# A change to a kernel

A Trainium2 kernel in raw Bass. Each change is traced through the code before it is run; then its result is given, and at the end why.

## The inputs

From the reference program:

~~~python
kernel_name = 'mk_gnn_resnorm_d4_gnn_r8_2c6a7d'
~~~

The reference program's inputs, by name, type and shape:

~~~text
x: float32 [12500, 32]
src: int32 [400000]
dst: int32 [400000]
edge_attr_2: float32 [400000, 2]
edge_attr_3: float32 [400000, 3]
edge_attr_5: float32 [400000, 5]
edge_weight: float32 [400000]
edge_weight1: float32 [400000, 1]
L0_gnn_W: float32 [6, 8, 8]
L1_gnn_weight: float32 [4, 4, 32, 32]
L2_gnn_g: float32 [32, 96]
L2_gnn_mu: float32 [3, 2]
L2_gnn_sigma: float32 [3, 2]
L2_gnn_root: float32 [32, 32]
L2_gnn_bias: float32 [32]
L3_gnn_w1: float32 [1, 64]
L3_gnn_b1: float32 [64]
L3_gnn_w2: float32 [64, 384]
L3_gnn_b2: float32 [384]
~~~

## The kernel

This version passes the check below. Parts that the changes do not touch are left out, as marked.

~~~python
import concourse.bass as bass
from concourse import mybir
from contextlib import ExitStack
import math
F32 = mybir.dt.float32
I32 = mybir.dt.int32
U32 = mybir.dt.uint32
BF16 = mybir.dt.bfloat16
ALU = mybir.AluOpType
ACT = mybir.ActivationFunctionType
AX = mybir.AxisListType
N, E = 12500, 400000
P = 128
TP = E // P
NP, NJ = 125, 100
T = 25
# ... lines 17 to 45 left out
class Count:
    def __init__(self, h):
        self.h, self.n, self.i, self.per, self.first = h, 0, None, 0, 0
    def up(self, by=1):
        self.n += by
        return self.h
    def now(self):
        return self.n if self.i is None else self.i * self.per + self.n
    def enter(self, i, per):
        self.i, self.per, self.first = i, per, self.n
    def leave(self, times):
        assert self.n - self.first == self.per, (self.n - self.first, self.per)
        self.n, self.i = self.first + times * self.per, None
def gnn_kernel(nc, x, src, dst, ea2, ea3, ea5, ew, ew1, W0, W1, G2, MU, SG, ROOT, BIAS, w1, b1, w2, b2, out):
    ctx = ExitStack()
    with ctx:
        ctx.enter_context(nc.allow_non_contiguous_dma(reason="small strided loads of weights and block heads"))
        def sb(name, shape, dt=F32):
            return ctx.enter_context(nc.sbuf_tensor("s_" + name, shape, dt))
# ... lines 65 to 67 left out
        def sem(name):
            if name not in sems:
                sems[name] = ctx.enter_context(nc.semaphore("m_" + name))
            return sems[name]
        scan_d = dram("scan", [E, 32])
        T0_d = dram("t0", [N, 128])
# ... lines 74 to 85 left out
        agg = sb("agg", [P, NJ * 32])
# ... lines 87 to 99 left out
        ident = sb("ident", [P, P])
# ... lines 101 to 111 left out
        w2r = sb("w2r", [P, 384])
# ... lines 113 to 128 left out
        psall = ctx.enter_context(nc.psum_tensor("psall", [P, 4096], F32))
        ps = [psall[:, 512 * i:512 * i + 512] for i in range(8)]
        dv = Count(sem("dv"))
# ... lines 132 to 135 left out
        mk = {}
        barriers = {}
        def barrier(e, name):
# ... lines 139 to 141 left out
            e.sem_inc(idle2 if name == "sync" else idle, 1)
        def held(e):
            e.sem_inc(idle, 1)
# ... lines 145 to 148 left out
        r3 = lambda a: a[0:NP, :].rearrange("p (j c) -> p j c", c=32)
        bj = lambda a: a[0:NP, :].unsqueeze(2).to_broadcast([NP, NJ, 32])
        C5 = NB // P
        cv = Carve()
# ... lines 153 to 166 left out
        cv = Carve()
# ... lines 168 to 180 left out
        iop = ps[7][:, 256:381]
        iob = iop.unsqueeze(1).to_broadcast([P, 5, 125])
        R5s = psall[:, 0:640].rearrange("p (s b) -> p s b", s=5)[:, :, 0:125]
        cv = Carve(4000)
        swa, swi, spos = cv(TP), cv(TP, I32), cv(TP)
        cv = Carve()
# ... lines 187 to 196 left out
        cv = Carve()
# ... lines 198 to 216 left out
        S1.tv = ps[7][:, 0:4 * T]
        S1.cen = ps[7][:, 200:204]
        S1.mr = psall[:, 2048:2048 + 32 * (T + 1)]
        S1.mrv = S1.mr.rearrange("p (f t) -> p f t", f=32)
        QUADS = [(4 * g, 4) for g in range(6)] + [(24, 1)]
        cv = Carve()
# ... lines 223 to 234 left out
        for layer in range(3):
# ... lines 236 to 248 left out
            L.mr = psall[:, 2048:2048 + 32 * (T + 1)]
# ... lines 250 to 253 left out
            L.sit = [a[:, :, 1:T + 1].rearrange("p f t -> p t f") for a in L.siv]
# ... lines 255 to 258 left out
            def ptmp(n, L=L):
# ... lines 260 to 262 left out
                return ps[6][:, o:o + T * n].rearrange("p (t c) -> p t c", t=T)
# ... lines 264 to 273 left out
            elif layer == 2:
# ... lines 275 to 277 left out
        cv = Carve()
        L3 = Layer()
        L3.gb = [cv(T * 32).rearrange("p (t c) -> p t c", t=T) for _ in range(4)]
        L3.idx = [cv(T, U32) for _ in range(4)]
        L3.fr = [cv(T * 9) for _ in range(2)]
        L3.HS = [cv(P * T) for _ in range(2)]
        L3.ds = [cv(P * T) for _ in range(2)]
        L3.sif, L3.sof, L3.mrf = ([cv(32 * (T + 1)) for _ in range(2)] for _ in range(3))
# ... lines 286 to 300 stand in the diff
        def bm2(a, n):
            return a.unsqueeze(2).to_broadcast([P, a.shape[1], n, a.shape[2]])
        def tt(i, k):
            return i * (T * BODY) + k * T
        def after(e):
            e.wait_ge(dv.h, dv.now())
# ... lines 307 to 327 left out
        def vector_setup(e):
# ... lines 329 to 335 left out
            e.tensor_reduce(fef[:, :], q2[:, 0:TP], AX.X, ALU.add).then_inc(dv.up(), 1)
# ... lines 337 to 342 left out
            e.tensor_scalar(dg, ident[:, :], dstf[:, 0:1], None, ALU.mult).then_inc(dv.up(), 1)
# ... lines 344 to 346 left out
            e.tensor_scalar(mfix[:, :], ps[0][:, 0:P], dstf[:, TP - 1:TP], None, ALU.is_equal).then_inc(dv.up(), 1)
# ... lines 348 to 357 left out
            e.tensor_copy(hh[0:NP], ps[1][0:NP, 0:NJ]).then_inc(dv.up(), 1)
# ... lines 359 to 362 left out
            e.tensor_copy(pidf[0:NP, :], ps[2][0:NP, 0:1]).then_inc(dv.up(), 1)
# ... lines 364 to 376 left out
        def vector_ends(e):
# ... lines 378 to 382 left out
            for j in range(NJ):
# ... lines 384 to 387 left out
                e.tensor_reduce(icf[0:NP, j:j + 1], junk[0:NP, 0:BL], AX.X, ALU.add).then_inc(dv.up(), 1)
# ... lines 389 to 421 left out
            e.memset(w2r[64:128, :], 0.0).then_inc(dv.up(), 1)
            after(e)
            wr = w2r[0:65, :].rearrange("h (b u q v) -> h b u q v", b=3, u=8, q=2)
# ... lines 425 to 435 left out
        def vector_split_src(e):
# ... lines 437 to 444 left out
            e.memset(agg[:, 0:1724], 0.0).then_inc(dv.up(), 1)
            after(e)
            e.memset(agg[:, 0:924].rearrange("p (t c) -> p t c", c=33)[:, :, 32:33], -1.0).then_inc(dv.up(), 1)
        def onehot(e, n, sl):
            return e.tensor_tensor(O[sl], h5[:, :, bass.ds(n, 1)].to_broadcast([P, 5, 125]), iob, ALU.is_equal)
        def vector_starts(e):
            e.tensor_copy(hb_.rearrange("p (s b) -> p s b", s=5), R5s).then_inc(dv.up(), 1)
            after(e)
            e.tensor_reduce(tot, hv.rearrange("p s b -> p b s"), AX.X, ALU.add).then_inc(dv.up(), 1)
# ... lines 454 to 478 left out
            for b in range(0, 125, 25):
# ... lines 480 to 484 left out
                e.tensor_reduce(bst[0:NP, 0:27], big.rearrange("p (t b) -> p t b", t=27), AX.X, ALU.add).then_inc(dv.up(), 1)
# ... lines 486 to 492 left out
            e.tensor_scalar(lst[0:NP, 0:1], ps[6][0:NP, 0:1], -1.0, None, ALU.add).then_inc(dv.up(), 1)
            e.tensor_scalar(lst[0:NP, 1:2], ps[6][0:NP, 1:2], 0.0, float(5 * E), ALU.is_equal, ALU.mult).then_inc(dv.up(), 1)
            e.tensor_scalar(gof[0:NP, 3:4], ps[6][0:NP, 1:2], -1.0, ps[6][0:NP, 0:1], ALU.mult, ALU.add).then_inc(dv.up(), 1)
# ... lines 496 to 501 left out
            e.tensor_reduce(mean[0:NP, 0:1], gof[0:NP, 0:3], AX.X, ALU.add).then_inc(dv.up(), 1)
# ... lines 503 to 517 left out
        def vector_chunk1(e, c, i, k):
            s4, s2 = k % 4, k % 2
            n0 = dv.n
            def up(ins, name=None):
                ins.then_inc(dv.up(), 1)
                if name:
                    ST[name] = dv.n - n0
# ... lines 525 to 532 left out
            def outer(t0, t1, name):
                up(e.tensor_tensor(xb[:, t0:t1], so_[:, t0:t1].unsqueeze(2).to_broadcast([P, t1 - t0, 4, 32]),
                                   tv[:, t0:t1].unsqueeze(3).to_broadcast([P, t1 - t0, 4, 32]), ALU.mult), name)
# ... lines 536 to 538 left out
            def rank(q):
# ... lines 540 to 543 left out
                up(e.tensor_reduce(pq[:, 5 * q:5 * q + 5].unsqueeze(2), tm, AX.X, ALU.add))
            def mix(g):
                t0, n = QUADS[g]
                yb = (k + g) % 2
                y = ps[2 + yb][:, 0:128 * n].rearrange("p (t o a) -> p t o a", t=n, a=4)
                w = S1.yw[yb][:, 0:128 * n]
                e.wait_ge(sem("p1_y"), c * 7 + (g + 3))
                up(e.tensor_tensor(w.rearrange("p (t o a) -> p t o a", t=n, a=4), y,
                                   tu[:, t0:t0 + n].unsqueeze(2).to_broadcast([P, n, 32, 4]), ALU.mult), f"mx{g}")
                prev()
                up(e.tensor_reduce(pay[:, t0:t0 + n, 0:32], w.rearrange("p (t o a) -> p t o a", t=n, a=4), AX.X, ALU.add))
# ... lines 555 to 572 left out
            e.wait_ge(sem(f"sc{s4}"), (0 if i is None else i * 400) + (416 if k == 4 else 16))
# ... lines 574 to 597 left out
        def vector_spread(e):
# ... lines 599 to 605 left out
            with e.Fori(0, 31) as i:
# ... lines 607 to 620 left out
        def vector_sums2(e, c, i, k, b):
# ... lines 622 to 626 left out
            for j in range(5):
# ... lines 628 to 630 left out
                e.scalar_tensor_tensor(out=F1.row[s2][:, NJ * t:NJ * t + NJ], in0=so_far, scalar=F1.ms[s2][:, t:t + 1],
                                       in1=ps[(k + b) % 2][:, NJ * j:NJ * j + NJ], op0=ALU.mult, op1=ALU.add).then_inc(dv.up(), 1)
        def vector_chunk2(e, c, i, k):
            i_ = 0 if i is None else i
            vector_rows2(e, i_, k, 0)
            if i is None:
                e.wait_ge(dv.h, v2_rows(0, 0))
                e.sem_inc(dv.up(5), 5)
# ... lines 639 to 643 left out
        def vector_fold(e):
# ... lines 645 to 649 left out
            with e.Fori(0, NC1 // 4) as i:
# ... lines 651 to 653 left out
            e.sem_inc(dv.h, 1)
            vector_sums2(e, NC1 - 1, NC1 // 4 - 1, 4, 4)
            dv.n = v2_sum(NC1 - 1, 4)
        def vector_table2(e):
# ... lines 658 to 662 left out
            for g in range(25):
                for q in range(4):
# ... lines 665 to 667 left out
                    e.tensor_tensor(xrv, xrv, ps[n % 6][0:NP, 96:128], ALU.add).then_inc(dv.up(), 1)
                    mk["t2", n] = dv.n
        def vector_layer0(e, L, i, k):
# ... lines 671 to 677 left out
            S = L.sit[s2]
# ... lines 679 to 715 left out
            e.tensor_reduce(S[:, :, 8:32], w7.rearrange("p m t c -> p t c m"), AX.X, ALU.add).then_inc(dv.up(), 1)
            e.tensor_reduce(S[:, :, 0:8], w4, AX.X, ALU.add).then_inc(dv.up(), 1)
        def vector_directions(e, L, i, k):
# ... lines 719 to 727 left out
            e.tensor_reduce(n2, SQ, AX.X, ALU.add).then_inc(dv.up(), 1)
# ... lines 729 to 758 left out
        def vector_layer2(e, L, i, k):
# ... lines 760 to 772 left out
            e.tensor_reduce(GS, DV, AX.X, ALU.add).then_inc(dv.up(), 1)
            mk[2, "gs", k] = dv.n
            wv = L.work.rearrange("p (q c) -> p q c", c=32)
            e.wait_ge(sem("ac_gs"), i * 5 + k + 1)
            e.wait_ge(sem(f"g2_{s}"), nth3(i, k) * 400)
            e.tensor_tensor(
                wv, g0.rearrange("p t (q c) -> p (t q) c", c=32),
                L.GSP.rearrange("p t (q o) -> p (t q) o", o=1).to_broadcast([P, 3 * T, 32]), ALU.mult).then_inc(dv.up(), 1)
# ... lines 781 to 791 stand in the diff
            f_ = L3.gb[k % 4][:, :, 8:32].rearrange("p t (v j) -> p t v j", v=8)
            return e.tensor_tensor(L3.gp[j].rearrange("p (t c v) -> p t c v", t=T, c=3), f_[:, :, :, j].unsqueeze(2).to_broadcast([P, T, 3, 8]),
                                   frp[k % 2][:, :, :, j:j + 1].to_broadcast([P, T, 3, 8]), ALU.mult)
        def back3(e, k, q):
            Sv = L3.sums[k % 2][:, :, 8:32].rearrange("p t (c u) -> p t c u", c=3)
            return e.tensor_tensor(L3.bp[q].rearrange("p (t u o) -> p t u o", t=T, u=8), Sv[:, :, q].unsqueeze(3).to_broadcast([P, T, 8, 3]),
                                   frp[k % 2][:, :, q].unsqueeze(2).to_broadcast([P, T, 8, 3]), ALU.mult)
        def vector_chunk3(e, c, i, k, first=False, last=False):
            s2, p2 = k % 2, (k - 1) % 2
# ... lines 801 to 817 stand in the diff
                e.tensor_tensor(
                    pr[:, :, 256:512], Rg[:, :, 256:384].unsqueeze(2).to_broadcast([P, n, 2, 128]),
                    L3.GE[s2][:, t0:t0 + n].rearrange("p t a v -> p (t a) v").unsqueeze(2).to_broadcast([P, 2 * n, 8, 16]), ALU.mult).then_inc(dv.up(), 1)
# ... lines 821 to 899 stand in the diff
            for a in range(2):
                e.memset(L3.sof[a], 0.0).then_inc(dv.up(), 1)
                e.memset(L3.mr[a][:, :, 0:1], 0.0).then_inc(dv.up(), 1)
                e.memset(L3.HS[a][64:128], 0.0).then_inc(dv.up(), 1)
                after(e)
                e.memset(L3.HS[a][64:65], 1.0).then_inc(dv.up(), 1)
            after(e)
            barrier(e, "vector")
            e.wait_ge(sem("g3_0"), 400)
# ... lines 909 to 919 stand in the diff
            with e.Fori(0, 30) as i:
                for k in range(1, 5):
                    vector_chunk3(e, i * 4 + k, i, k)
            for k in range(1, 5):
                vector_chunk3(e, 120 + k, 30, k, last=k == 4)
            dv.n = mk["base3"] + 125 * PER3
            n = 0
            for name in BACK3:
                e.wait_ge(dv.h, mk["base3"] + 125 * PER3 + n)
                if AT3[name] - 1 > n:
                    e.sem_inc(dv.h, AT3[name] - 1 - n)
                vector_back3(e, 125, 125, name)
                n = AT3[name]
            dv.n = v3(125, "sc")
        vector_body = {0: vector_layer0, 2: vector_layer2}
        DV_CHUNK = {0: 27, 2: 25}
        def vector_edges(e, layer):
# ... lines 937 to 942 left out
            with e.Fori(0, IT) as i:
# ... lines 944 to 957 left out
        def vector_ends_of(e, layer):
            barrier(e, "vector")
            if layer != 1:
# ... lines 961 to 963 left out
                e.memset(agg[0:NP, :], 0.0).then_inc(dv.up(), 1)
                e.wait_ge(sem(f"pe_tail{layer}"), 1)
                e.wait_ge(sem(f"frow{layer}"), 16)
                e.tensor_tensor(frow[:, :], frow[:, :], ps[7][:, 0:32], ALU.add).then_inc(dv.up(), 1)
# ... lines 968 to 970 left out
            else:
                e.memset(agg[0:NP, :], 0.0).then_inc(dv.up(), 1)
# ... lines 973 to 975 left out
            if layer == 1:
                for r in range(3):
                    e.wait_ge(sem("ld_tail"), 16 * 3)
                    after(e)
                    e.scalar_tensor_tensor(out=agg[0:NP, :], in0=F1.tail[r][0:NP], scalar=cross[0:NP, r:r + 1], in1=agg[0:NP, :], op0=ALU.mult, op1=ALU.add).then_inc(dv.up(), 1)
                after(e)
                e.tensor_tensor(r3(xs), r3(xs), agg[0:NP, :].rearrange("p (c j) -> p j c", c=32), ALU.add).then_inc(dv.up(), 1)
            elif layer == 2:
                e.tensor_tensor(r3(agg), r3(agg), bj(rc), ALU.mult).then_inc(dv.up(), 1)
                after(e)
                e.tensor_tensor(xs[0:NP, :], agg[0:NP, :], xr[0:NP, 0:NJ * 32], ALU.add).then_inc(dv.up(), 1)
            else:
                e.tensor_tensor(xs[0:NP, :], xs[0:NP, :], agg[0:NP, :], ALU.add).then_inc(dv.up(), 1)
            after(e)
            e.tensor_reduce(mean[0:NP, :], r3(xs), AX.X, ALU.add).then_inc(dv.up(), 1)
# ... lines 991 to 993 left out
            e.tensor_tensor(r3(xs), r3(xs), bj(mean), ALU.subtract).then_inc(dv.up(), 1)
# ... lines 995 to 997 left out
            e.tensor_reduce(var[0:NP, :], r3(ta), AX.X, ALU.add).then_inc(dv.up(), 1)
# ... lines 999 to 1004 left out
            e.tensor_tensor(r3(xs), r3(xs), bj(sd), ALU.mult).then_inc(dv.up(), 1)
# ... lines 1006 to 1045 left out
        def scalar_table(e, layer):
            _, st, xT = tb[layer]
            w = 128 if layer == 0 else 96
            for g in range(25):
# ... lines 1050 to 1053 left out
                e.activation(xT[s], ps[6 + s][:, 0:NP], ACT.Copy).then_inc(sem(f"t{layer}_xT"), 1)
                for q in range(4):
# ... lines 1056 to 1059 left out
                    e.activation(st[s][0:NP, w * q:w * q + w], ps[n % 6][0:NP, 0:w], ACT.Copy).then_inc(sem(f"t{layer}_out"), 1)
        def scalar_chunk1(e, c, i, k):
            i_ = 0 if i is None else i
            s4, s2 = k % 4, k % 2
            e.wait_ge(sem(f"sc{s4}"), (0 if i is None else i * 400) + (416 if k == 4 else 16))
            e.activation(S1.pay[s4].rearrange("p (t c) -> p t c", c=33)[:, :, 32:33], lo[:, bass.ds(c * T, T)].unsqueeze(2), ACT.Copy).then_inc(sem("p1_lo"), 1)
            e.wait_ge(sem(f"inj1_{s4}"), nth4(i_, k) * 16)
            e.wait_ge(dv.h, v1(c - 1, "scan"))
            e.activation(S1.siv[s2][:, :, 1:T + 1].rearrange("p f t -> p t f"), S1.inj[s4].rearrange("p (t f) -> p t f", t=T), ACT.Copy)
            e.activation(S1.mrv[:, :, 1:T + 1], mask[:, bass.ds(c * T, T)].unsqueeze(1).to_broadcast([P, 32, T]), ACT.Copy).then_inc(sem("p1_si"), 1)
# ... lines 1070 to 1073 left out
            for d, o_ in ((1, S1.tv), (0, S1.tu)):
                e.activation(o_.rearrange("p (t m) -> p t m", t=T), te[:, :, d], ACT.Relu, scale=-1.0 / H3C, bias=ones[:, 0:1]).then_inc(sem("p1_b"), 1)
            for g, (t0, n) in enumerate(QUADS):
# ... lines 1077 to 1079 left out
                e.activation(S1.xT[xb][:, 0:128 * n], ps[6][:, 0:128 * n], ACT.Copy).then_inc(sem("p1_x"), 1)
        def scalar_spread(e):
            e.sem_inc(sem("p1_b"), 2)
            e.sem_inc(sem("p1_si"), 4)
            e.sem_inc(sem("p1_x"), 1)
            barrier(e, "scalar")
            e.wait_ge(sem("ld_wt1"), 64)
            e.activation(S1.wt.rearrange("p (o a) -> p o a", a=4), S1.wl.rearrange("p (a o) -> p o a", a=4), ACT.Copy).then_inc(sem("p1_w"), 1)
            scalar_chunk1(e, 0, None, 0)
            with e.Fori(0, 31) as i:
                for k in range(1, 5):
                    scalar_chunk1(e, i * 4 + k, i, k)
        def scalar_chunk2(e, c, i, k):
            s2 = k % 2
            e.wait_ge(dv.h, v2_sum(c - 2, 4))
            e.activation(F1.ms[s2], xr[:, bass.ds(c * T, T)], ACT.Copy).then_inc(sem("q_m"), 1)
            if i is not None:
                scalar_store2(e, c - 1, k - 1)
        def scalar_store2(e, c, k):
            e.wait_ge(dv.h, v2_sum(c, 4))
            e.sem_inc(idle2, 1)
            e.dma_start(fold_d.rearrange("(p t) n -> p (t n)", p=P)[:, bass.ds(c * (T * NJ), T * NJ)] if not isinstance(c, int) else
                        fold_d.rearrange("(p t) n -> p (t n)", p=P)[:, c * (T * NJ):(c + 1) * (T * NJ)], F1.row[k % 2]).then_inc(sem(f"rowd1_{k % 2}"), 16)
        def scalar_fold(e):
            for a in range(2):
                e.sem_inc(sem(f"rowd1_{a}"), 16)
            barrier(e, "scalar")
            scalar_chunk2(e, 0, None, 0)
            with e.Fori(0, NC1 // 4) as i:
# ... lines 1109 to 1112 left out
            e.wait_ge(sem("rowd1_1"), 16 * (NC1 // 2 + 1))
        def scalar_layer2(e, L, i, k):
            per = mk[2, "per"]
            e.wait_ge(dv.h, i * per + mk[2, "n2", k])
            e.activation(L.n2, L.n2, ACT.Sqrt).then_inc(sem("ac_n2"), 1)
            e.wait_ge(dv.h, i * per + mk[2, "gs", k])
            e.activation(L.GSP, L.GS, ACT.Exp, scale=-0.5).then_inc(sem("ac_gs"), 1)
# ... lines 1120 to 1141 stand in the diff
            e.wait_ge(sem(f"rowd3_{p2}"), nth2(i, k - 1) * 16)
            e.activation(L3.row[p2].rearrange("p (t f) -> p t f", t=T), L3.so[p2][:, :, 1:T + 1].rearrange("p f t -> p t f"), ACT.Copy).then_inc(sem("rowc3"), 1)
            e.wait_ge(sem("rowc3"), c + 2)
            at = (c - 1) * (T * 32)
            e.dma_start(scan_d.rearrange("(p t) f -> p (t f)", p=P)[:, at:at + T * 32] if isinstance(c, int) else
                        scan_d.rearrange("(p t) f -> p (t f)", p=P)[:, bass.ds(at, T * 32)], L3.row[p2]).then_inc(sem(f"rowd3_{p2}"), 16)
        def scalar_chunk3(e, c, i, k, first=False, last=False):
            if not first:
                scalar_part3(e, c, k)
# ... lines 1151 to 1172 stand in the diff
                    scalar_chunk3(e, i * 4 + k, i, k)
# ... lines 1174 to 1179 stand in the diff
        def scalar_edges(e, layer):
            L = layers[layer]
            barrier(e, "scalar")
            per = mk[layer, "per"]
            e.sem_inc(sem(f"rowc{layer}"), 2)
            for k in range(2):
                e.sem_inc(sem(f"rowd{layer}_{k}"), 16)
            with e.Fori(0, IT) as i:
                for k in range(BODY):
                    s2 = k % 2
                    e.wait_ge(dv.h, i * per + mk[layer, "scan", k - 1] if k else (i - 1) * per + mk[layer, "scan", BODY - 1])
                    e.activation(L.mrv[:, :, 1:T + 1], mask[:, bass.ds(tt(i, k), T)].unsqueeze(1).to_broadcast([P, 32, T]), ACT.Copy).then_inc(sem(f"am{layer}"), 1)
# ... lines 1192 to 1195 left out
                    e.activation(L.row[s2].rearrange("p (t f) -> p t f", t=T), L.sov[s2][:, :, 1:T + 1].rearrange("p f t -> p t f"), ACT.Copy).then_inc(sem(f"rowc{layer}"), 1)
# ... lines 1197 to 1227 left out
        def tensor_setup(e):
            e.wait_ge(dv.h, mk["dg"])
            e.matmul(ps[0][:, 0:P], ones[:, :], dg, start=True, stop=True).then_inc(sem("pe_setup"), 1)
            e.wait_ge(dv.h, mk["heads"])
            for c in range(C5):
                m = e.matmul(ps[1][0:NP, 0:NJ], ohh[:, c], ohl[:, c], start=c == 0, stop=c == C5 - 1)
            m.then_inc(sem("pe_setup"), 1)
            e.wait_ge(dv.h, mk["hcum"])
            e.matmul(ps[2][0:NP, 0:1], tri[0:NP, 0:NP], hcum[0:NP, NJ - 1:NJ], start=True, stop=True).then_inc(sem("pe_setup"), 1)
        def tensor_table(e, layer):
            wt, _, xT = tb[layer]
            e.wait_ge(sem(f"ld_wt{layer}"), 16 * 3)
            for g in range(25):
# ... lines 1241 to 1243 left out
                e.transpose(ps[6 + s][:, 0:NP], xs[0:NP, 128 * g:128 * g + 128], ident[0:NP, 0:NP]).then_inc(sem(f"t{layer}_tr"), 1)
                e.wait_ge(sem(f"t{layer}_xT"), g + 1)
                for q in range(4):
# ... lines 1247 to 1252 left out
                    e.matmul(ps[n % 6][0:NP, 0:128], xT[s][32 * q:32 * q + 32], wt[32 * q:32 * q + 32], start=True, stop=True).then_inc(sem(f"t{layer}_mm"), 1)
        def both(e, lhsT, rhs, start):
            e.matmul(R5s[:, 0:4], lhsT, rhs[:, 0:4], start=start, stop=True, skip_group_check=True)
            return e.matmul(R5s[:, 4], lhsT, rhs[:, 4], start=start, stop=True, skip_group_check=True)
        def tensor_starts(e):
# ... lines 1258 to 1260 left out
            e.matmul(ps[6][0:125, 0:1], cum[0:1, :], ones[0:1, 0:1], start=True, stop=True).then_inc(sem("pe_til"), 1)
            e.matmul(ps[6][0:125, 1:2], tls[0:1, :], ones[0:1, 0:1], start=True, stop=True).then_inc(sem("pe_til"), 1)
        def tensor_chunk1(e, c, k):
            def turn(g):
                t0, n = QUADS[g]
                e.wait_ge(dv.h, v1(c, "oA" if t0 < 12 else "oB"))
                e.wait_ge(sem("p1_x"), c * 7 + (g + 1))
                for t in range(n):
                    m = e.transpose(ps[6][:, 128 * t:128 * t + 128], S1.xb[:, 128 * (t0 + t):128 * (t0 + t) + 128], ident[:, :])
                m.then_inc(sem("p1_t"), 1)
            def weigh(g):
                t0, n = QUADS[g]
# ... lines 1273 to 1275 left out
                for t in range(n):
                    m = e.matmul(ps[2 + yb][:, 128 * t:128 * t + 128], S1.xT[yb][:, 128 * t:128 * t + 128], S1.wt, start=True, stop=True)
# ... lines 1278 to 1297 left out
        def tensor_spread(e):
            e.sem_inc(sem("p1_t"), 7)
            e.sem_inc(sem("p1_y"), 2)
# ... lines 1301 to 1303 left out
            with e.Fori(0, 31) as i:
# ... lines 1305 to 1310 left out
        def tensor_chunk2(e, c, k):
            s2 = k % 2
            for b in range(5):
                e.wait_ge(dv.h, v2_rows(c, b))
                for j in range(5):
                    for g in range(4):
                        m = e.matmul(ps[(k + b) % 2][32 * g:32 * g + 32, NJ * j:NJ * j + NJ], F1.rowv[s2][:, g, 5 * b + j, 0:32],
                                     F1.OHv[(k + b) % 2][:, g, j], start=True, stop=True)
                m.then_inc(sem("q_y"), 1)
        def tensor_fold(e):
            e.sem_inc(sem("q_y"), 10)
            barrier(e, "tensor")
            tensor_chunk2(e, 0, 0)
# ... lines 1324 to 1343 stand in the diff
                both(e, ones[0:1, :], zr[0:1].rearrange("p (a b) -> p a b", a=5)[:, :, 0:125], True).then_inc(sem("cnt_pe"), 5)
            barrier(e, "tensor")
            if layer == 0:
                with e.Fori(0, IT) as i:
                    for k in range(BODY):
                        tensor_layer0(e, L, i, k)
        def tensor_ends_of(e, layer):
            barrier(e, "tensor")
            if layer != 1:
                e.wait_ge(dv.h, mk[layer, "tails"])
                e.matmul(ps[7][:, 0:32], mfix[:, :], tails[:, :], start=True, stop=True).then_inc(sem(f"pe_tail{layer}"), 1)
# ... lines 1355 to 1378 left out
        def gpsimd_setup(e):
# ... lines 1380 to 1383 left out
            e.memset(ident[:, :], 0.0).then_inc(sem("po_setup"), 1)
            e.wait_ge(sem("po_setup"), 5)
            e.affine_select(out=ident[:, :], in_=ident[:, :], compare_op=ALU.not_equal, fill=1.0,
# ... lines 1387 to 1396 left out
        def gpsimd_chunk1(e, c, i, k):
# ... lines 1398 to 1402 left out
            for t in range(T):
                e.indirect_dma_start(
                    pay_d, bass.IndirectOffsetOnAxis(ap=S1.adr[s4][:, t:t + 1], axis=0), S1.pay[s4][:, 33 * t:33 * t + 33], None).then_inc(sem(f"sc{s4}"), 16)
        def gpsimd_spread(e):
            for s in range(4):
                e.indirect_dma_start(
                    S1.pay[s][:, 0:32], None, scan_d, bass.IndirectOffsetOnAxis(ap=fe[:, 0:1], axis=0)).then_inc(sem(f"sc{s}"), 16)
            barrier(e, "gpsimd")
            gpsimd_chunk1(e, 0, None, 0)
            with e.Fori(0, 31) as i:
                for k in range(1, 5):
                    gpsimd_chunk1(e, i * 4 + k, i, k)
            for s in range(4):
                e.wait_ge(sem(f"sc{s}"), (32 if s == 0 else 31) * 400 + 16)
            held(e)
        def gpsimd_chunk3(e, c, i, k):
# ... lines 1419 to 1421 left out
            e.wait_ge(dv.h, v3(c - 4, "mA0"))
# ... lines 1423 to 1426 left out
        def gpsimd_edges3(e):
            barrier(e, "gpsimd")
            gpsimd_chunk3(e, 0, 0, 0)
            with e.Fori(0, 31) as i:
                for k in range(1, 5):
                    gpsimd_chunk3(e, i * 4 + k, i, k)
        def gpsimd_edges(e, layer):
            L = layers[layer]
            barrier(e, "gpsimd")
            with e.Fori(0, IT) as i:
# ... lines 1437 to 1447 left out
        def gpsimd_ends_of(e, layer):
# ... lines 1449 to 1458 left out
            if layer == 1:
                for f in range(32):
                    e.indirect_dma_start(
                        agg[0:NP, NJ * f:NJ * f + NJ], None, fold_d,
                        bass.IndirectOffsetOnAxis(ap=endb[0:NP, f:f + 1], axis=0), bounds_check=P * Q1 - 1, oob_is_err=False).then_inc(sem("ng1"), 16)
                return
            for j in range(NJ):
                e.indirect_dma_start(
                    agg[0:NP, 32 * j:32 * j + 32], None, scan_d,
# ... lines 1468 to 1534 left out
        def sync_chunk1(e, c, k):
            s4 = k % 4
            e.wait_ge(sem("p1_si"), c + 1)
            e.sem_inc(idle2, 1)
            e.dma_start(S1.inj[s4], inj_d[0:E, :].rearrange("(p t) f -> p (t f)", p=P)[:, bass.ds(c * (32 * T), 32 * T)]).then_inc(sem(f"inj1_{s4}"), 16)
            e.wait_ge(dv.h, v1(c - 4, "tent"))
            e.sem_inc(idle2, 1)
            e.dma_start(S1.at[s4], ea2.rearrange("(p t) d -> p (t d)", p=P)[:, bass.ds(c * (2 * T), 2 * T)]).then_inc(sem(f"at1_{s4}"), 16)
        def sync_spread(e):
# ... lines 1544 to 1547 left out
            with e.Fori(0, 31) as i:
# ... lines 1549 to 1551 left out
        def sync_chunk2(e, c, k):
            s2 = k % 2
            e.wait_ge(sem("q_y"), c * 5 + 5)
            e.sem_inc(idle2, 1)
            e.dma_start(F1.rows[s2].rearrange("p (g w) -> p g w", g=4),
                        pay_d.rearrange("(p g q) c -> p g (q c)", p=P, g=4)[:, :, bass.ds(c * (33 * T), 33 * T)]).then_inc(sem(f"ro1_{s2}"), 16)
        def sync_fold(e):
            barrier(e, "sync")
            sync_chunk2(e, 0, 0)
            with e.Fori(0, NC1 // 4) as i:
                for k in range(1, 5):
                    sync_chunk2(e, i * 4 + k, k)
        def sync_rows3(e, c, i, k):
            s = k % 4
            e.wait_ge(dv.h, v3(c - 4, "mA0"))
            e.sem_inc(idle2, 1)
# ... lines 1568 to 1572 left out
        def sync_edges3(e):
# ... lines 1574 to 1577 left out
            with e.Fori(0, 31) as i:
                for k in range(1, 5):
# ... lines 1580 to 1582 left out
                    e.sem_inc(idle2, 1)
                    e.wait_ge(sem("ac_h"), c)
                    e.sem_inc(idle2, 1)
# ... lines 1586 to 1588 left out
        def sync_edges(e, layer):
            L = layers[layer]
            barrier(e, "sync")
            if layer == 2:
                for k in range(3):
                    e.sem_inc(sem(f"yst{k}"), 16)
            with e.Fori(0, IT) as i:
                for k in range(BODY):
# ... lines 1597 to 1600 left out
                    e.sem_inc(idle2, 1)
                    e.dma_start(L.idx[s].bitcast(I32), src_v[:, bass.ds(tt(i, k), T)]).then_inc(sem(f"ix{layer}_{s}"), 16)
                    if layer == 0:
                        for o, w_, a_ in ((0, 1, ew1), (1, 3, ea3), (4, 5, ea5)):
                            e.dma_start(L.at[s][:, o * T:(o + w_) * T], a_.rearrange("(p t) d -> p (t d)", p=P)[:, bass.ds(tt(i, k) * w_, T * w_)]).then_inc(sem(f"at0_{s}"), 16)
                        e.dma_start(pay_d.rearrange("(p t) c -> p (t c)", p=P)[:, bass.ds(i * 4356 + k * 858, 924 if k == 4 else 858)], agg[:, 0:924 if k == 4 else 858]).then_inc(sem("fill_p"), 16)
                        e.dma_start(inj_d[0:E, :].rearrange("(p t) f -> p (t f)", p=P)[:, bass.ds(tt(i, k) * 32, 800)], agg[:, 924:1724]).then_inc(sem("fill_z"), 16)
                    elif layer == 2:
                        e.dma_start(L.at[s], ea2.rearrange("(p t) d -> p (t d)", p=P)[:, bass.ds(tt(i, k) * 2, T * 2)]).then_inc(sem(f"at2_{s}"), 16)
                        e.wait_ge(dv.h, (i - ago) * per + mk[2, "Rn", b_])
                        e.sem_inc(idle2, 1)
                        e.dma_start(L.dirs[s], ea3.rearrange("(p t) d -> p (t d)", p=P)[:, bass.ds(tt(i, k) * 3, T * 3)]).then_inc(sem(f"dr2_{s}"), 16)
                    if layer == 2:
                        e.wait_ge(dv.h, i * per + mk[2, "Y", k])
                        e.sem_inc(idle2, 1)
# ... lines 1616 to 1619 left out
            if layer == 2:
                e.dma_start(Y_d[:, TP * 9:(TP + T) * 9], L.YS[1]).then_inc(sem("yst1"), 16)
                for k, last in ((0, 3), (1, 4), (2, 2)):
                    e.wait_ge(sem(f"yst{k}"), nth3(IT - 1, last) * 16 + (32 if k == 1 else 16))
# ... lines 1624 to 1698 left out
~~~

## The check

Each version is built for the chip and then run in the instruction-level simulator with its race detector on. The run must end, and the outputs must be finite and agree with the reference within bounds. A version can fail by a data race, a semaphore race, a deadlock, NaN or inf, wrong values, a read of memory that it has not written, or a refusal by the build. The simulator fills memory that was never written with NaN and refuses most reads of bytes that still belong to an earlier tile.

## Change 1, to the kernel above

~~~diff
--- before.py
+++ after.py
@@ -286,15 +286,19 @@
         L3.si, L3.so, L3.mr = ([a.rearrange("p (f t) -> p f t", f=32) for a in b] for b in (L3.sif, L3.sof, L3.mrf))
         L3.sit = [a[:, :, 1:T + 1].rearrange("p f t -> p t f") for a in L3.si]
         L3.row = [cv(32 * T) for _ in range(2)]
-        L3.prod = [cv(3 * 512).rearrange("p (t c) -> p t c", t=3) for _ in range(3)]
+        L3.prod = [cv(3 * 512).rearrange("p (t c) -> p t c", t=3) for _ in range(2)]
+        L3.prodP = agg[:, 0:3072].rearrange("p (t c) -> p t c", t=6)
         L3.sums = [cv(T * 32).rearrange("p (t c) -> p t c", t=T) for _ in range(2)]
         L3.G = [cv(T * 16).rearrange("p (t c) -> p t c", t=T) for _ in range(2)]
         L3.GE = [cv(T * 32).rearrange("p (t a c) -> p t a c", t=T, a=2) for _ in range(2)]
         L3.gp = [cv(T * 24) for _ in range(3)]
         L3.bp = [ta[:, T * 24 * a:T * 24 * (a + 1)] for a in range(3)]
-        L3.gv = L3.gp[1].rearrange("p (t c v) -> p t c v", t=T, c=3)
-        GROUPS = [(3 * g, 3) for g in range(8)] + [(24, 1)]
-        BANK = [3 * (g % 2) for g in range(8)] + [6]
+        GROUPS = [(5 * (g // 2) + 3 * (g % 2), 3 - g % 2) for g in range(10)]
+        BANK = [3 * (g % 2) for g in range(10)]
+        ONPE = (0, 2)
+        ONDVE = [g for g in range(10) if g not in ONPE]
+        L3.rot = psall[:, 2560:2560 + T * 24]
+        L3.vs = ps[6][:, 96:288]
         frp = [ps[7][:, 225 * a:225 * a + 225].rearrange("p (t c j) -> p t c j", t=T, c=3) for a in range(2)]
         def b3(a, n):
             return a.unsqueeze(3).to_broadcast([P, a.shape[1], a.shape[2], n])
@@ -781,11 +785,11 @@
             mk[2, "g", k] = dv.n
             after(e)
             e.tensor_reduce(L.sit[s2], L.work.rearrange("p (t q c) -> p t c q", t=T, q=3), AX.X, ALU.add).then_inc(dv.up(), 1)
-        ORDER = ("mA0 mB0 mA1 mB1 r0 bk0 mA2 mB2 r1 bk1 mA3 mB3 r2 bk2 ba mA4 mB4 r3 ca bs mA5 mB5 r4 sc al0 al1 "
-                 "mA6 mB6 r5 al2 aa mA7 mB7 r6 ag mA8 mB8 r7 r8").split()
+        ORDER = ("mA0 mB0 mA1 mB1 bk0 mA2 mB2 r1 bk1 mA3 mB3 bk2 mA4 mB4 r3 mA5 mB5 r4 al0 mA6 mB6 r5 ca sc al1 "
+                 "mA7 mB7 r6 al2 mA8 mB8 r7 mA9 mB9 r8 r9").split()
         PER3 = len(ORDER)
         AT3 = {name: n + 1 for n, name in enumerate(ORDER)}
-        BACK3, NEXT3 = ("bk0", "bk1", "bk2", "ba", "ca", "bs", "sc"), ("al0", "al1", "al2", "aa", "ag")
+        BACK3 = ("bk0", "bk1", "bk2", "ca", "sc")
         def v3(c, name):
             return c * PER3 + (mk["base3"] + AT3[name])
         def along3(e, k, j):
@@ -801,17 +805,22 @@
             R = psall[:, :].rearrange("p (b c) -> p b c", c=512)
             done = lambda name: e.wait_ge(dv.h, v3(c, name))
             done_before = lambda name: e.wait_ge(dv.h, v3(c - 1, name))
-            def skip(names):
-                done_before(ORDER[-1]) if names[0] == ORDER[0] else done(ORDER[AT3[names[0]] - 2])
-                e.sem_inc(dv.up(len(names)), len(names))
+            def skip(name):
+                done(ORDER[AT3[name] - 2])
+                e.sem_inc(dv.up(1), 1)
+            def prod(g):
+                return L3.prodP[:, 3 * ONPE.index(g):3 * ONPE.index(g) + 3] if g in ONPE else L3.prod[ONDVE.index(g) % 2][:, 0:GROUPS[g][1]]
             def mul(g):
                 t0, n = GROUPS[g]
                 Rg = R[:, BANK[g]:BANK[g] + n]
-                pr = L3.prod[g % 3][:, 0:n]
+                pr = prod(g)
                 if g == 0:
                     e.wait_ge(sem("ac_G"), c + 1)
-                e.wait_ge(sem("pe_r"), c * 25 + (t0 + n + 50))
-                done(f"r{g - 3}") if g > 2 else done_before(f"r{g + 6}")
+                    e.wait_ge(sem("pe_v"), c + 1)
+                e.wait_ge(sem("pe_r"), c * 10 + (g + 21))
+                if g in ONDVE:
+                    m = ONDVE.index(g)
+                    done(f"r{ONDVE[m - 2]}") if m > 1 else done_before(f"r{ONDVE[m + 6]}")
                 e.tensor_tensor(
                     pr[:, :, 0:256].rearrange("p t (b v) -> p t b v", v=16), Rg[:, :, 0:256].rearrange("p t (b v) -> p t b v", v=16),
                     L3.G[s2][:, t0:t0 + n].unsqueeze(2).to_broadcast([P, n, 16, 16]), ALU.mult).then_inc(dv.up(), 1)
@@ -821,79 +830,64 @@
             def red(g):
                 t0, n = GROUPS[g]
                 done(f"mB{g}")
-                if g == 0:
-                    e.wait_ge(sem("ac_0"), c)
+                if g == ONDVE[0]:
+                    e.wait_ge(sem("ac_B"), c + 1)
                 e.tensor_reduce(L3.sums[s2][:, t0:t0 + n].rearrange("p t c -> p (t c)"),
-                                L3.prod[g % 3][:, 0:n].rearrange("p t (b v) -> p (t b) v", v=16), AX.X, ALU.add).then_inc(dv.up(), 1)
+                                prod(g).rearrange("p t (b v) -> p (t b) v", v=16), AX.X, ALU.add).then_inc(dv.up(), 1)
             def along(j):
+                if last:
+                    skip(f"al{j}")
+                    return
                 if j == 0:
                     e.wait_ge(sem(f"g3_{(k + 1) % 4}"), nth4(i, k + 1) * 400)
                     e.wait_ge(sem("ac_M"), c + 2)
-                    done_before("ag")
+                    e.wait_ge(sem("pe_a"), c + 1)
                 along3(e, k + 1, j).then_inc(dv.up(), 1)
-            if first:
-                back_ = lambda *names: skip(names)
-            else:
-                back_ = lambda *names: [vector_back3(e, c, k, n) for n in names]
+            def back(name):
+                if first:
+                    skip(name)
+                else:
+                    vector_back3(e, c, k, name)
             mul(0)
             mul(1)
-            red(0)
-            back_("bk0")
+            back("bk0")
             mul(2)
             red(1)
-            back_("bk1")
+            back("bk1")
             mul(3)
-            red(2)
-            back_("bk2", "ba")
+            back("bk2")
             mul(4)
             red(3)
-            back_("ca", "bs")
             mul(5)
             red(4)
-            back_("sc")
-            if last:
-                skip(("al0", "al1"))
-            else:
-                along(0)
-                along(1)
+            along(0)
             mul(6)
             red(5)
-            if last:
-                skip(("al2", "aa"))
-            else:
-                along(2)
-                done("al1")
-                e.tensor_tensor(L3.gp[0], L3.gp[0], L3.gp[1], ALU.add).then_inc(dv.up(), 1)
+            back("ca")
+            back("sc")
+            along(1)
             mul(7)
             red(6)
-            if last:
-                skip(("ag",))
-            else:
-                done("aa")
-                e.wait_ge(sem("ac_G"), c + 1)
-                e.tensor_tensor(L3.gv, L3.gp[0].rearrange("p (t c v) -> p t c v", t=T, c=3),
-                                L3.gp[2].rearrange("p (t c v) -> p t c v", t=T, c=3), ALU.add).then_inc(dv.up(), 1)
+            along(2)
             mul(8)
             red(7)
+            mul(9)
             red(8)
+            red(9)
         def vector_back3(e, c, k, name):
             s2, p2 = k % 2, (k - 1) % 2
             if name in ("bk0", "bk1", "bk2"):
                 if name == "bk0":
-                    e.wait_ge(dv.h, v3(c - 1, "r8"))
+                    e.wait_ge(dv.h, v3(c - 1, "r9"))
+                    e.wait_ge(sem("ac_V"), c + 1)
+                    e.wait_ge(sem("pe_b"), c + 1)
                 back3(e, k - 1, int(name[2])).then_inc(dv.up(), 1)
-            elif name == "ba":
-                e.wait_ge(dv.h, v3(c, "bk1"))
-                e.tensor_tensor(L3.bp[0], L3.bp[0], L3.bp[1], ALU.add).then_inc(dv.up(), 1)
             elif name == "ca":
+                e.wait_ge(dv.h, v3(c - 1, "sc"))
                 e.tensor_copy(L3.si[p2][:, :, 0:1], L3.so[s2][:, :, T:T + 1]).then_inc(dv.up(), 1)
-            elif name == "bs":
-                e.wait_ge(dv.h, v3(c, "ba"))
-                bp = [a.rearrange("p (t u o) -> p t u o", t=T, u=8) for a in L3.bp]
-                e.tensor_tensor(L3.sit[p2][:, :, 8:32].rearrange("p t (u o) -> p t u o", u=8), bp[0], bp[2], ALU.add).then_inc(dv.up(), 1)
             else:
-                e.wait_ge(dv.h, v3(c, "bs"))
-                e.wait_ge(sem("ac_0"), c)
+                e.wait_ge(dv.h, v3(c, "ca"))
+                e.wait_ge(sem("ac_B"), c + 2)
                 e.wait_ge(sem("rowc3"), c)
                 e.tensor_tensor_scan(L3.sof[p2], L3.mrf[p2], L3.sif[p2], 0.0, ALU.mult, ALU.add).then_inc(dv.up(), 1)
         def vector_edges3(e):
@@ -909,11 +903,6 @@
             e.wait_ge(sem("ac_M"), 1)
             for j in range(3):
                 along3(e, 0, j).then_inc(dv.up(), 1)
-            after(e)
-            e.tensor_tensor(L3.gp[0], L3.gp[0], L3.gp[1], ALU.add).then_inc(dv.up(), 1)
-            after(e)
-            e.tensor_tensor(L3.gv, L3.gp[0].rearrange("p (t c v) -> p t c v", t=T, c=3),
-                            L3.gp[2].rearrange("p (t c v) -> p t c v", t=T, c=3), ALU.add).then_inc(dv.up(), 1)
             mk["base3"] = dv.n
             vector_chunk3(e, 0, 0, 0, first=True)
             assert dv.n == mk["base3"] + PER3
@@ -1120,22 +1109,32 @@
         def scalar_hidden3(e, i, k, c):
             s2 = k % 2
             e.wait_ge(sem(f"ds3_{s2}"), nth2(i, k) * 16)
-            e.wait_ge(sem("pe_r"), c * 25 + 25)
+            e.wait_ge(sem("pe_r"), c * 10 + 10)
             e.activation(L3.HS[s2][0:64], L3.ds[s2][0:64], ACT.Relu, scale=w1c[:, 0:1], bias=w1c[:, 1:2]).then_inc(sem("ac_h"), 1)
         def scalar_frames3(e, i, k):
             s2 = k % 2
             e.wait_ge(sem(f"fr3_{s2}"), nth2(i, k) * 16)
             e.activation(ps[7][:, 225 * s2:225 * s2 + 225], L3.fr[s2], ACT.Copy).then_inc(sem("ac_M"), 1)
-        def scalar_split3(e, k):
+        def scalar_split3(e, c, k):
             G, GE = L3.G[k % 2], L3.GE[k % 2]
+            gv = L3.rot.rearrange("p (t c v) -> p t c v", t=T, c=3)
+            e.wait_ge(sem("pe_a"), c + 1)
             e.activation(G[:, :, 0:8], L3.gb[k % 4][:, :, 0:8], ACT.Copy)
-            e.activation(G[:, :, 8:16], L3.gv[:, :, 0], ACT.Copy)
-            e.activation(GE[:, :, 0, 0:8], L3.gv[:, :, 2], ACT.Copy, scale=-1.0)
-            e.activation(GE[:, :, 1, 0:8], L3.gv[:, :, 1], ACT.Copy)
-            e.activation(GE[:, :, :, 8:16], L3.gv[:, :, 1:3], ACT.Copy).then_inc(sem("ac_G"), 1)
+            e.activation(G[:, :, 8:16], gv[:, :, 0], ACT.Copy)
+            e.activation(GE[:, :, 0, 0:8], gv[:, :, 2], ACT.Copy, scale=-1.0)
+            e.activation(GE[:, :, 1, 0:8], gv[:, :, 1], ACT.Copy)
+            e.activation(GE[:, :, :, 8:16], gv[:, :, 1:3], ACT.Copy).then_inc(sem("ac_G"), 1)
         def scalar_part3(e, c, k):
-            e.wait_ge(dv.h, v3(c - 1, "r8"))
-            e.activation(L3.sit[(k - 1) % 2][:, :, 0:8], L3.sums[(k - 1) % 2][:, :, 0:8], ACT.Copy).then_inc(sem("ac_0"), 1)
+            e.wait_ge(dv.h, v3(c - 1, "r9"))
+            e.wait_ge(sem("ac_V"), c + 1)
+            e.activation(L3.sit[(k - 1) % 2][:, :, 0:8], L3.sums[(k - 1) % 2][:, :, 0:8], ACT.Copy)
+        def scalar_vectors3(e, c, k):
+            e.wait_ge(sem("pe_b"), c + 2)
+            e.activation(L3.sit[(k - 1) % 2][:, :, 8:32], L3.rot.rearrange("p (t f) -> p t f", t=T), ACT.Copy).then_inc(sem("ac_B"), 1)
+        def scalar_sums3(e, c, k):
+            e.wait_ge(sem("pe_v"), c + 2)
+            e.activation(L3.sums[k % 2][:, 0:10].rearrange("p (a b) c -> p a (b c)", a=2)[:, :, 0:96],
+                         L3.vs.rearrange("p (a w) -> p a w", a=2), ACT.Copy).then_inc(sem("ac_V"), 1)
         def scalar_row3(e, c, i, k):
             p2 = (k - 1) % 2
             e.wait_ge(dv.h, v3(c, "sc"))
@@ -1151,22 +1150,26 @@
             e.activation(L3.mr[k % 2][:, :, 1:T + 1], mask[:, bass.ds(c * T, T)].unsqueeze(1).to_broadcast([P, 32, T]), ACT.Copy)
             if not last:
                 scalar_hidden3(e, i, k + 1, c + 1)
+            if not first:
+                scalar_vectors3(e, c, k)
+            if not last:
                 e.wait_ge(dv.h, v3(c, "bk2"))
                 scalar_frames3(e, i, k + 1)
             if not first:
                 scalar_row3(e, c, i, k)
+            scalar_sums3(e, c, k)
             if not last:
-                e.wait_ge(dv.h, v3(c, "ag"))
-                scalar_split3(e, k + 1)
+                scalar_split3(e, c + 1, k + 1)
         def scalar_edges3(e):
             barrier(e, "scalar")
             e.sem_inc(sem("rowc3"), 2)
+            e.sem_inc(sem("ac_B"), 2)
+            e.sem_inc(sem("ac_V"), 1)
             for a in range(2):
                 e.sem_inc(sem(f"rowd3_{a}"), 16)
             scalar_frames3(e, 0, 0)
             scalar_hidden3(e, 0, 0, 0)
-            e.wait_ge(dv.h, mk["base3"])
-            scalar_split3(e, 0)
+            scalar_split3(e, 0, 0)
             scalar_chunk3(e, 0, 0, 0, first=True)
             with e.Fori(0, 30) as i:
                 for k in range(1, 5):
@@ -1174,6 +1177,7 @@
             for k in range(1, 5):
                 scalar_chunk3(e, 120 + k, 30, k, last=k == 4)
             scalar_part3(e, 125, 125)
+            scalar_vectors3(e, 125, 125)
             scalar_row3(e, 125, 31, 1)
             e.wait_ge(sem("rowd3_0"), 16 * (63 + 1))
             e.wait_ge(sem("rowd3_1"), 16 * (62 + 1))
@@ -1324,20 +1328,83 @@
             with e.Fori(0, NC1 // 4) as i:
                 for k in range(1, 5):
                     tensor_chunk2(e, i * 4 + k, k)
-        def tensor_chunk3(e, c, k):
-            e.wait_ge(sem("ac_h"), c + 1)
+        def tensor_turn3(e, buf, j, name):
+            for a, b in ((0, 512), (512, T * 24)):
+                m = e.matmul(L3.rot[:, a:b], ident[:, :], buf[j][:, a:b], start=j == 0, stop=j == 2, skip_group_check=True)
+            if j == 2:
+                m.then_inc(sem(name), 1)
+        def tensor_chunk3(e, c, k, first=False, last=False):
             hv_ = L3.HS[k % 2].rearrange("h (p t) -> h p t", p=P)
-            for g, (t0, n) in enumerate(GROUPS):
-                e.wait_ge(dv.h, v3(c - 1, "mB8") if g == 8 else v3(c, f"mB{g - 2}") if g > 1 else v3(c - 1, f"mB{g + 6}"))
+            def radial(g):
+                t0, n = GROUPS[g]
+                if g == 0:
+                    e.wait_ge(sem("ac_h"), c + 1)
+                e.wait_ge(dv.h, v3(c, f"mB{g - 2}") if g > 1 else v3(c - 1, f"mB{g + 8}"))
                 for t in range(n):
-                    e.matmul(ps[BANK[g] + t][:, 0:384], hv_[:, :, t0 + t], w2r[:, :], start=True, stop=True).then_inc(sem("pe_r"), 1)
+                    m = e.matmul(ps[BANK[g] + t][:, 0:384], hv_[:, :, t0 + t], w2r[:, :], start=True, stop=True)
+                m.then_inc(sem("pe_r"), 1)
+            def back(q):
+                if first:
+                    return
+                if q == 0:
+                    e.wait_ge(sem("ac_G"), c + 1)
+                e.wait_ge(dv.h, v3(c, f"bk{q}"))
+                tensor_turn3(e, L3.bp, q, "pe_b")
+            def along(j):
+                if last:
+                    return
+                if j == 0:
+                    e.wait_ge(sem("ac_B"), c + 2)
+                    e.wait_ge(sem("ac_V"), c + 2)
+                e.wait_ge(dv.h, v3(c, f"al{j}"))
+                tensor_turn3(e, L3.gp, j, "pe_a")
+            def over_v(part):
+                if part == 0:
+                    e.wait_ge(dv.h, v3(c, "mB2"))
+                    e.wait_ge(sem("ac_V"), c + 1)
+                    e.wait_ge(sem("ac_B"), c + 2)
+                for v in range(4 * part, 4 * part + 4):
+                    m = e.matmul(L3.vs.rearrange("p (t b) -> p t b", t=6), ident[:, :], L3.prodP.rearrange("p t (b v) -> p t b v", v=16)[:, :, :, v],
+                                 start=v == 0, stop=v == 15, skip_group_check=True)
+                if part == 3:
+                    m.then_inc(sem("pe_v"), 1)
+            radial(0)
+            radial(1)
+            radial(2)
+            back(0)
+            radial(3)
+            radial(4)
+            back(1)
+            radial(5)
+            back(2)
+            radial(6)
+            over_v(0)
+            over_v(1)
+            radial(7)
+            over_v(2)
+            over_v(3)
+            radial(8)
+            along(0)
+            along(1)
+            radial(9)
+            along(2)
         def tensor_edges3(e):
-            e.sem_inc(sem("pe_r"), 50)
+            e.sem_inc(sem("pe_r"), 20)
+            e.sem_inc(sem("pe_b"), 2)
+            e.sem_inc(sem("pe_v"), 1)
             barrier(e, "tensor")
-            tensor_chunk3(e, 0, 0)
-            with e.Fori(0, 31) as i:
+            for j in range(3):
+                e.wait_ge(dv.h, mk["base3"] - 2 + j)
+                tensor_turn3(e, L3.gp, j, "pe_a")
+            tensor_chunk3(e, 0, 0, first=True)
+            with e.Fori(0, 30) as i:
                 for k in range(1, 5):
                     tensor_chunk3(e, i * 4 + k, k)
+            for k in range(1, 5):
+                tensor_chunk3(e, 120 + k, k, last=k == 4)
+            for q in range(3):
+                e.wait_ge(dv.h, v3(125, f"bk{q}"))
+                tensor_turn3(e, L3.bp, q, "pe_b")
         def tensor_edges(e, layer):
             L = layers[layer]
             if layer == 0:
~~~

### Trace

1. Hunks in order.
 - Layout: `L3.prod` goes from three slots to two. New `L3.prodP` sits in `agg[:, 0:3072]`. Ten groups of 3 and 2 edges use banks 0-2 and 3-4. `L3.rot` is psall 2560:3160 (bank 5 and bank 6 columns 0:88) and `L3.vs` is bank 6 columns 96:288.
 - `ORDER`, `BACK3` and the waits of `vector_chunk3` change, and the reductions of groups 0 and 2 leave VectorE.
 - `vector_back3` loses `ba` and `bs`. The prologue loses its two adds.
 - ScalarE: `ac_0` goes. `ac_B`, `ac_V`, `scalar_vectors3` and `scalar_sums3` come, and the split reads `rot`.
 - TensorE: identity matmuls with `pe_b`, `pe_a`, `pe_v`; `pe_r` counts groups; the last four chunks are peeled.

2. Does `ORDER` match issue order? The calls give mul0, mul1, bk0, mul2, r1, bk1, mul3, bk2, mul4, r3, mul5, r4, al0, mul6, r5, ca, sc, al1, mul7, r6, al2, mul8, r7, mul9, r8, r9. The string is the same, with 20+8+3+2+3 = 36 entries. Skips: bk0 waits for mB1, al0 for r4, al1 for sc, al2 for r6, each the preceding entry. In the epilogue bk0 has place 5, so 4 is added first; bk1 9, bk2 12, ca 23, sc 24 follow the same way.

3. Groups: t0 = 0,3,5,8,...,20,23 with n = 3,2 alternating, 25 edges in all. `radial(g)` waits for mB{g-2}, or for mB8 and mB9 of the chunk before, which are the last readers of the same banks. `pe_r`: start 20, after group g of chunk c it is 10c+21+g, which is what `mul` awaits. `scalar_hidden3` for chunk c+1 awaits 10c+20, meaning every radial of chunk c-1 has read the shared HS slot.

4. Product slots: `ONDVE` = 1,3,4,5,6,7,8,9. g=1 awaits the previous r8 (index 6, slot 0) and g=3 the previous r9 (slot 1). g=4 awaits r1, g=5 r3, g=6 r4, g=7 r5, g=8 r6, g=9 r7, and each of these is issued earlier. For `prodP`, `mul(0)` awaits `pe_v` at c+1. It starts at 1, and over_v of c-1 brings it to c+1. The PE reads of `agg` are therefore finished before the overwrite.

5. Is `agg` live here? `vector_ends_of` does `e.memset(agg[0:NP, :], 0.0)` after its barrier before gathering, so no value must survive the edge phase. The layer 0 fill DMAs read it in an earlier phase; the barrier body is left out. mA and mB write all 512 columns of each of six edges on 128 partitions before over_v waits for mB2. No unwritten partition enters the contraction with the identity.

6. Shapes: over_v moves [P, 6, 32] with step 16 into 192 fp32 columns inside bank 6, v=0 starting and v=15 stopping. The copy takes `sums[:, 0:10]` as two blocks of 160, first 96 each: edges 0-2 and 5-7, exactly groups 0 and 2. `tensor_turn3` splits 600 columns at 512, so each matmul stays in one bank. fp32 operands and the fp32 PSUM output are legal. The layouts (t c v) and (t u o) match the old destinations.

7. Bank 6 holds two accumulations. Can one start clear the other's bits? The Trainium skill's PSUM page states that a first matmul clears the bits of the whole bank in its quadrants. PE order is back 0..2 (closed after radial 5), then over_v 0..3, then along 0..2. No two groups are open together, and cleared bits leave data intact. Radials between them use banks 0-4 only.

8. Can ScalarE read bank 6 while TensorE writes it?
 - `back(0)` at c awaits `ac_G` c+1, the split of c, which lies after sums3 of c-1 on ScalarE.
 - over_v at c awaits `ac_B` c+2 (start 2, one per chunk from c=1, so vectors3 of c) and `ac_V` c+1 (sums3 of c-1).
 - `along(0)` awaits `ac_V` c+2, sums3 of c.
 - At c=0 back is absent, so over_v could meet split(0). It awaits mB2, and `mul(0)` awaited `ac_G` 1, so it is ordered.
 - The epilogue back has no ScalarE wait of its own, but awaits bk0 of 125, which awaits `ac_V` 126, that is sums3(124).

 Each pairing is ordered through its own semaphore chain.

9. Bank 7: frames(c+1) is written after bk2(c). al0(c) waits for `ac_M` c+2, and the next bk reads come later on VectorE. The epilogue has no frame write. No collision arises.

10. `sums`: bk0(c) awaits r9 of c-1 and `ac_V` c+1. r1(c) awaits `ac_B` c+1; that vectors3(c-1) follows part3(c-1) in ScalarE's FIFO, so the old scalar columns were read. sums3(c) follows `pe_v` c+2, hence mB2(c), hence bk of c-1, the last VectorE readers of that slot. ScalarE and VectorE write disjoint edges.

11. `bp` and `gp`: bk0(c) awaits `pe_b` c+1, which starts at 2 and is c+1 after back of c-1. al0(c) awaits `pe_a` c+1, prologue 1 plus c. The prologue PE waits base3-2, base3-1, base3, one for each along. vectors3(c) needs `pe_b` c+2; at 125 that is 127 = 2+124+1. split(c+1) awaits `pe_a` c+2, which implies al2(c), after mB9(c-1), so the G slot is free. Gather reuse of `gb` at mA0(c-4) is ordered through `ac_G`.

12. Scan: sc awaits ca and `ac_B` c+2, covering part3 and vectors3, since part3 precedes on ScalarE. The mask buffer `mr` was written in chunk c-1. ca awaits sc of c-1 and reads `so[s2]`, its output. In chunk 1 it reads the memset zero. `rowc3` at c covers the row read two chunks back.

13. Is there a cycle? ScalarE per chunk: part3, mask, hidden, vectors3 (needs bk0-2 on PE), frames, row (needs sc), sums3 (needs over_v), split (needs along2). sc needs vectors3 and radial 6; radial 6 precedes over_v on PE. over_v needs vectors3, which precedes row. al1 follows sc and precedes mul7. `along(0)` needs sums3, which needs sc, already issuable. `along(1)` sits before radial 9, and al1 does not depend on radial 9; al2 comes before mul9. back1 and back2 need bk1 and bk2, both ahead of the mul5 and mul6 that need the following radials. First chunk: back is skipped and the seeds `ac_B` 2, `ac_V` 1, `pe_v` 1 meet the waits. In the last chunk PE omits along, and ScalarE omits split and hidden, consistently. No cycle appears.

14. Left-out lines: the synchronizing loads of `fr` and the Carve class are not visible; Carve use shrinks by one product slot. Nothing printed still names `ba`, `bs`, `aa`, `ag` or `ac_0`.

15. Weighing: every new count checks at the first, middle and last trips, and the groups in bank 6 are sequential. The riskiest access is over_v and `rot` sharing bank 6 with ScalarE reads, closed by `e.wait_ge(sem("ac_B"), c + 2)` and the `ac_V` waits. The forecast is a pass, with remaining risk in the unseen lines.

Verdict before the run: it passes the check (chance of passing: 85 in 100).

### Result

The version passed the check. It also gave the right result on a Trainium2 chip.

## Why change 1 passed

A near version failed with a data race:

~~~text
PsumBankConflict: PSUM bank conflict (core 0): PE WRITE(psall) and the earlier Activation READ(psall) both use PSUM bank 6, partitions 0-31, and nothing orders them: the earlier instruction is Activation instruction #2965 and engine PE is only synchronized with Activation instructions through #2964.
Prior Instruction I-6388 : ACT Activation wait:S[m_pe_v]>=2 out=[dt.float32@s_arena_set+26214:[[34700, 128], [160, 2], [1, 96]]] in=[dt.float32@psall_set+3168:[[4096, 128], [1, 192]], 0, 1, 0] func=ActivationFunctionType.Copy  update:S[m_ac_V]++1
[cut]
~~~

From that version to this one:

~~~diff
--- before.py
+++ after.py
@@ -1356,4 +1356,5 @@
                 if j == 0:
                     e.wait_ge(sem("ac_B"), c + 2)
+                    e.wait_ge(sem("ac_V"), c + 2)
                 e.wait_ge(dv.h, v3(c, f"al{j}"))
                 tensor_turn3(e, L3.gp, j, "pe_a")
@@ -1362,4 +1363,5 @@
                     e.wait_ge(dv.h, v3(c, "mB2"))
                     e.wait_ge(sem("ac_V"), c + 1)
+                    e.wait_ge(sem("ac_B"), c + 2)
                 for v in range(4 * part, 4 * part + 4):
                     m = e.matmul(L3.vs.rearrange("p (t b) -> p t b", t=6), ident[:, :], L3.prodP.rearrange("p t (b v) -> p t b v", v=16)[:, :, :, v],
@@ -1376,13 +1378,13 @@
             radial(5)
             back(2)
+            radial(6)
             over_v(0)
-            radial(6)
             over_v(1)
             radial(7)
+            over_v(2)
+            over_v(3)
+            radial(8)
             along(0)
-            over_v(2)
-            radial(8)
             along(1)
-            over_v(3)
             radial(9)
             along(2)
~~~

The weakest place is bank 6. It holds `L3.vs`, columns 96:288, and the last 88 columns of `L3.rot`. TensorE writes both and ScalarE reads both, at disjoint columns. The PSUM page makes bank × quadrant the unit of conflict, so disjoint columns do not help.

The near version's message names the Activation read of `psall_set+3168`, 192 wide, waiting `m_pe_v>=2`. That is `scalar_sums3` of chunk 0. The PE write is not named. Likely it is `along(2)` of chunk 0, which followed `over_v(3)` and waited only for `al2`. `al0` waits `ac_M` 2, which orders PE after `scalar_frames3`, the copy just before the reported one, and no further.

Now all of `over_v` precedes `along(0)`, and `e.wait_ge(sem("ac_V"), c + 2)` holds it: seed 1 plus one per chunk gives c+2 only after `scalar_sums3` of c. Likewise `ac_B` c+2 puts `over_v` after `scalar_vectors3` of c, a pair the near version also left open (no message shows it).

The regrouping removes another fault, not run alone: `along(0)` starts a group in bank 6 while `over_v` was open. By the PSUM page that start clears the bank's bits, so `over_v(2)` would overwrite its partial sum.

The trace in hindsight. Step 8 decided it. It takes `back`, `over_v` and `along(0)` against the ScalarE reads of bank 6 and counts the semaphores: `ac_B` reaches c+2 at `scalar_vectors3` of c, and `ac_V` reaches c+2 at `scalar_sums3` of c. Step 7 closes the clearing of written bits by showing that the three PE groups never overlap. Step 13 shows that the late `ac_V` wait makes no cycle. Recounted, 36 entries, 10c+20 and 127 all hold. Steps 5 and 14 leaned on left-out lines (the body of the barrier behind the `agg` fill DMAs, the `fr` loads, Carve); the passing simulator run found no fault there, and the chip run gave the right result.

To carry over. When a change puts two TensorE accumulations into one PSUM bank that ScalarE drains, check that no group starts while the other is open, and that each group's first write waits for every ScalarE read of that bank, even at other columns.
